# A change to a kernel

A Trainium2 kernel in raw Bass. Each change is traced through the code before it is run; then its result is given, and at the end why.

## The inputs

The reference program's inputs, by name, type and shape:

~~~text
L0_attn_inputs_embeds: float32 [8, 256, 128]
L0_attn_Wqkv: float32 [12, 384, 128]
L0_attn_bqkv: float32 [12, 384]
L0_attn_Wproj: float32 [12, 128, 128]
L0_attn_bproj: float32 [12, 128]
L0_ffn_q_w: float32 [128, 128]
L0_ffn_k_w: float32 [128, 128]
L0_ffn_v_w: float32 [128, 128]
L0_ffn_out_w: float32 [128, 128]
L0_ffn_gate_w: float32 [128, 128]
L0_ffn_gate_b: float32 [128]
L0_ffn_scale_w: float32 [16, 8]
L0_ffn_n1_g: float32 [128]
L0_ffn_n1_b: float32 [128]
L0_ffn_n2_g: float32 [128]
L0_ffn_n2_b: float32 [128]
L0_ffn_moe_gate_w: float32 [128, 8]
L0_ffn_moe_gate_b: float32 [8]
L0_ffn_w1: float32 [8, 128, 256]
L0_ffn_b1: float32 [8, 256]
L0_ffn_ln_g: float32 [8, 256]
L0_ffn_ln_b: float32 [8, 256]
L0_ffn_w2: float32 [8, 256, 128]
L0_ffn_b2: float32 [8, 128]
L0_ffn_res_scale: float32 [8]
~~~

## The kernel

This version passes the check below. Parts that the changes do not touch are left out, as marked.

~~~python
import numpy as np
import concourse.bass as bass
from concourse import mybir
from concourse.alu_op_type import AluOpType as ALU
from contextlib import ExitStack
fp32 = mybir.dt.float32
bf16 = mybir.dt.bfloat16
u32 = mybir.dt.uint32
ACT = mybir.ActivationFunctionType
AX = mybir.AxisListType
P = 128
B, T, C = 8, 256, 128
TT = T // P
NT = B * TT
L = 12
H = 16
HD = C // H
E, F = 8, 256
FC = F // P
GB = 4
Q4 = 4
QW = P // Q4
EPS = 1e-5
SCALE = float(np.float32(1.0) / np.sqrt(np.float32(HD)))
NS = (NT * P + (E - 1) * (P - 1)) // P
NX = NS + 2
NSLOT = 3
CBQ, CBP, CKT, CVT, CQT, CPT, CQN = 0, 1, 2, 2 + C, 2 + 2 * C, 2 + 3 * C, 2 + 4 * C
CQB = CQN + C
WCOLS = CQB
BQ = C + B
def build(nc, x_d, lw_d, lb_d, fw, consts, out_d):
    ctx = ExitStack()
    with ctx:
        def sb(name, shape, dt=fp32):
            return ctx.enter_context(nc.sbuf_tensor(name, shape, dt))
        def sem(name):
            return ctx.enter_context(nc.semaphore(name))
        X = sb("X", [P, B, TT, C])
        XT = sb("XT", [P, B, T])
        IR = sb("IR", [P, B, C])
        BR = sb("BR", [B, 2, 2 * C])
        KV = sb("KV", [P, 2 * C])
        MEAN = sb("MEAN", [P, B])
        MEAN0 = sb("MEAN0", [P, B])
        MSUM = sb("MSUM", [P, B])
        IDN = sb("IDN", [P, P])
        MASK = sb("MASK", [P, Q4, QW])
        DIAG = sb("DIAG", [B, B])
        AVG = sb("AVG", [P, P])
        arena = sb("ARENA", [P, 10752])
        at = [0]
        def piece(n, *dims):
            v = arena[:, at[0]:at[0] + n]
            at[0] += n
            names = "abcd"[:len(dims)]
            return v.rearrange(f"p ({' '.join(names)}) -> p {' '.join(names)}", **dict(zip(names, dims)))
        G = piece(B * C, B, C)
        RT = piece(B * C, B, C)
        IA = piece(2 * B * C, 2, B, C)
        U = piece(B * C, B, C)
        GV = piece(B * C, B, C)
        MF = piece(B * C, B, C)
        BT = piece(B * BQ, B, BQ)
        V8 = piece(B * C, B, C)
        WL = piece(2 * (WCOLS + B), 2, WCOLS + B)
        at[0] = 0
        HT = piece(NT * P, NT, P)
        QF = piece(NT * P, NT, P)
        QP = piece(3 * NT * P // 2, 3 * NT * P // 2).bitcast(bf16).rearrange("p (s t) -> p s t", s=3)
        KP = piece(3 * NT * P // 2, 3 * NT * P // 2).bitcast(bf16).rearrange("p (s t) -> p s t", s=3)
        KF = HT
        ON = HT
        OTS = sb("OTS", [P, 3, Q4, T])
        VT = sb("VT", [P, NT + TT, H, HD])
        VS = sb("VS", [P, NSLOT, TT, H, QW])
        PT = sb("PT", [P, 4, 2, T])
        STK = sb("STK", [P, 2, NSLOT, H, T], bf16)
        QS, KS = STK[:, 0], STK[:, 1]
        TH = sb("TH", [P, NT, P])
        X2 = sb("X2", [P, NT, C])
        NM = sb("NM", [P, NSLOT, H, TT])
        SHF = sb("SHF", [TT * H // 2, 2, P])
        SH = sb("SH", [TT * H // 2, 2, 3, P], bf16)
        RC = sb("RC", [P, 2, H])
        QW_ = {n: sb(n, [P, C]) for n in ("qw", "kw", "vw", "ow", "gw")}
        SWB = sb("SWB", [P, P])
        SWC = sb("SWC", [P, 1])
        GBH = sb("GBH", [P, 2])
        EM = sb("EM", [P, P])
        ROWS = sb("ROWS", [P, 4, C])
        MG = sb("MG", [P, E])
        ER = sb("ER", [P, 3, E])
        NH = sb("NH", [P, NT])
        ST = sb("ST", [P, NT, 6])
        MV = sb("MV", [P, NT, 2])
        VE = sb("VE", [P, NT])
        RS = sb("RS", [P, NT])
        OT = QF
        late = STK[:].rearrange("p a b c d -> p (a b c d)").bitcast(fp32)
        la = [0]
        def late_piece(n):
            la[0] += n
            return late[:, la[0] - n:la[0]]
        X2T = late_piece(NT * P)
        ACC = late_piece(NT * C).rearrange("p (n c) -> p n c", n=NT)
        XS = late_piece(4 * C).rearrange("p (u k c) -> p u k c", u=2, k=2)
        YS = late_piece(4 * C).rearrange("p (u k c) -> p u k c", u=2, k=2)
        XST = late_piece(4 * P).rearrange("p (u t) -> p u t", u=2)
        HN = late_piece(4 * F).rearrange("p (u k f) -> p u k f", u=2, k=2)
        GT = late_piece(4 * F).rearrange("p (u c t) -> p u c t", u=2, c=FC)
        W1 = sb("W1", [P, E, F])
        W2 = sb("W2", [P, E, FC, C])
        LNW = sb("LNW", [P, 2, FC, E])
# ... lines 115 to 119 left out
        ALF = sb("ALF", [3, 2])
# ... lines 121 to 124 left out
        NB = sb("NB", [P, NT])
        vals = VT[:].rearrange("p n h d -> p (n h d)")
        va = [0]
        def value_piece(n, a, b):
            va[0] += n
            return vals[:, va[0] - n:va[0]].rearrange("p (a b) -> p a b", a=a)
        RT8 = [value_piece(NT * E, NT, E) for n in range(3)]
        OH = value_piece((NT + 1) * E, NT + 1, E)
        BASE = value_piece(NT * E, NT, E)
        UNIT = value_piece(P * 2, 2, P)
        SC_ = value_piece(E * NT + E * E + NX, 1, E * NT + E * E + NX)[:, 0]
        FULL = value_piece(E * NT, E, NT)
        BEFORE = value_piece(E * E, E, E)
        LATER = value_piece(NX * (E - 2), NX, E - 2)
        TILES = SC_[:, 0:E * NT].rearrange("p (e k) -> p e k", e=E)
        LOWER = SC_[:, E * NT:E * NT + E * E].rearrange("p (e d) -> p e d", e=E)
        TILE = SC_[:, E * NT + E * E:]
        NTILE, START = sb("NTILE", [P, E]), sb("START", [P, E])
        SLOT, TEXP = sb("SLOT", [P, NT]), sb("TEXP", [P, NX])
        SLOTI = sb("SLOTI", [P, NT], u32)
        TEXPI = sb("TEXPI", [P, NX], u32)
        R1 = [sb(f"R1_{n}", [P, NT]) for n in range(6)]
        RSC = sb("RSC", [P, NT])
        WS = sb("WS", [P, NT])
        SW = sb("SW", [P, NT])
        PS = ctx.enter_context(nc.psum_tensor("PS", [P, 8, 512], fp32))
        scr = nc.dram_tensor("parts", (2, H, 3, HD, (NT + TT) * P), bf16).ap()
        xs_d = nc.dram_tensor("sorted_x2", (NS * P, C), fp32).ap()
        ys_d = nc.dram_tensor("sorted_outputs", (NS * P, C), fp32).ap()
        scm = nc.dram_tensor("shifts", (NSLOT, 3, H, T), bf16).ap()
        def bank(g, k):
            return PS[:, 4 * g + k, :]
        def batches(ap):
            return ap.rearrange("p (b c) -> p b c", b=GB)
# ... lines 159 to 161 left out
        s_zero = sem("pool_constants_set")
# ... lines 163 to 172 left out
        s_row = sem("mean_keys_values_done")
        s_kv = sem("mean_keys_values_copied")
        s_v8 = sem("mean_values_spread")
        s_qbd = sem("mean_queries_done")
        s_qb = sem("mean_queries_ready")
        s_k = sem("ktv_done")
        s_m = sem("ktv_masked")
        s_r = sem("rt_done")
        s_rt = sem("rt_ready")
# ... lines 182 to 191 left out
        s_stk0 = sem("stack_constants_set")
# ... lines 193 to 203 left out
        s_xtc = sem("x1t_copied")
        s_q = sem("queries_done")
        s_qf = sem("queries_copied")
        s_kd = sem("keys_done")
        s_kf = sem("keys_scaled")
        s_z = sem("query_scale_done")
        s_th = sem("query_scale_tanh")
        s_v = sem("values_done")
        s_vt = sem("values_copied")
        s_qs = sem("queries_scaled")
        s_swb = sem("scale_weights_spread")
        s_q1, s_q1r, s_q2, s_q3 = (sem(f"query_{n}") for n in ("part_1", "rest_1", "part_2", "part_3"))
        s_k1, s_k1r, s_k2, s_k3 = (sem(f"key_{n}") for n in ("part_1", "rest_1", "part_2", "part_3"))
        s_scr = sem("parts_stored")
# ... lines 218 to 255 left out
        s_zf = sem("sorted_rows_cleared")
# ... lines 257 to 283 left out
        NPAIR = NS // 2
        assert NS % 2 == 0 and NPAIR % 2 == 1
        def tile_experts(engine, first, n):
            return nc.values_load_multi_w_load_instructions(
                TEXPI[0:1, bass.ds(first, n)], engines=(engine,), min_val=0, max_val=E - 2,
                skip_runtime_bounds_check_because="it counts E - 2 comparisons")[1]
        def alone(engine, semaphore, value):
            engine.wait_ge(semaphore, value)
            engine.nop(nofuse=True)
        XN = X[:].rearrange("p b t c -> p (b t) c")
        cols = lambda i: slice(4 * P * i, 4 * P * (i + 1))
        flat = lambda ap: ap.rearrange("p a c -> p (a c)")
        XTF = XT[:].rearrange("p b t -> p (b t)")
        SROW = 3 * QW
        KEXP, KMAX = SROW + 3, 2 * QW + HD
        @block.sync
        def _(sp):
# ... lines 301 to 303 left out
            sp.dma_start(IDN[:], consts["ident"]).then_inc(s_const, 16)
            sp.dma_start(MASK[:], consts["mask"]).then_inc(s_const, 16)
            sp.dma_start(DIAG[:], consts["diag"]).then_inc(s_const, 16)
            sp.dma_start(B1F, fw["b1"].broadcast_to([3, E * F])).then_inc(s_eb, 16)
            sp.dma_start(ALF[:], consts["alf"]).then_inc(s_eb, 16)
            sp.dma_start(B2F, fw["b2"].broadcast_to([3, E * C])).then_inc(s_ebp, 16)
            for u in range(2):
                sp.dma_start(WL[:, u, 0:WCOLS], lw_d[u]).then_inc(s_w[u], 16)
                sp.dma_start(BR[:, u, :], lb_d[u:u + 1, :].broadcast_to([B, 2 * C])).then_inc(s_w[u], 16)
            sp.wait_ge(s_vsz, 1)
            sp.dma_start(xs_d.rearrange("(p n) c -> p (n c)", p=P), VS[:].rearrange("p a b c d -> p (a b c d)")[:, 0:NS * C]).then_inc(s_zf, 16)
            with sp.Fori(0, L // 2 - 1) as i:
                for u in range(2):
                    sp.wait_ge(s_mean, 2 * i + u + 2)
                    sp.dma_start(WL[:, u, 0:WCOLS], lw_d[bass.ds(2 * i + u + 2, 1)].rearrange("l p c -> p (l c)")).then_inc(s_w[u], 16)
                    sp.dma_start(BR[:, u, :], lb_d[bass.ds(2 * i + u + 2, 1), :].broadcast_to([B, 2 * C])).then_inc(s_w[u], 16)
            for n, w in QW_.items():
                sp.dma_start(w[:], fw[n]).then_inc(s_wf, 16)
            sp.dma_start(SWC[:], fw["swc"]).then_inc(s_wf, 16)
            sp.dma_start(EM[:], consts["em"]).then_inc(s_wf, 16)
            sp.dma_start(GBH[:, 0:1], fw["gb"]).then_inc(s_we, 16)
            sp.dma_start(ROWS[:], fw["rows"].broadcast_to([P, 4 * C]).rearrange("p (r c) -> p r c", r=4)).then_inc(s_we, 16)
            sp.dma_start(ER[:], fw["er"].broadcast_to([P, 3 * E]).rearrange("p (r c) -> p r c", r=3)).then_inc(s_we, 16)
            sp.dma_start(MG[:], fw["mg"]).then_inc(s_we, 16)
            sp.dma_start(W1[:], fw["w1"]).then_inc(s_we, 16)
            sp.dma_start(W2[:], fw["w2"]).then_inc(s_we, 16)
            sp.dma_start(LNW[:], fw["lnw"]).then_inc(s_we, 16)
            for i in range(4):
                sp.wait_ge(s_q3, i + 1)
                sp.wait_ge(s_k3, i + 1)
                for n, part in enumerate((QP, KP)):
                    for s in range(3):
                        sp.dma_start(scr[n, :, s, :, cols(i)], part[:, s, cols(i)]).then_inc(s_scr, 16)
            for n, part in enumerate((QP, KP)):
                for s in range(3):
                    sp.dma_start(scr[n, :, s, :, B * T:], part[:, s, (B - 1) * T:]).then_inc(s_scr, 16)
            def load_stack(n, slot):
                tok = bass.ds(n * T, T)
                q = scr[0, :, :, :, tok].rearrange("h s d t -> s d h t")
                k = scr[1, :, :, :, tok].rearrange("h s d t -> (s d) h t")
                row = 0
                for part, times in ((0, 3), (1, 2), (2, 1)):
                    for _ in range(times):
                        sp.dma_start(QS[HD * row:HD * (row + 1), slot], q[part]).then_inc(s_stk[slot], 16)
                        row += 1
                row = 0
                for parts in (3, 2, 1):
                    sp.dma_start(KS[HD * row:HD * (row + parts), slot], k[0:HD * parts]).then_inc(s_stk[slot], 16)
                    row += parts
            def load_shift(n, slot, half):
                heads = slice(half * H // 2, (half + 1) * H // 2)
                sp.wait_ge(s_shd, 2 * n + half + 1)
                sp.dma_start(scm[slot, :, heads, :].rearrange("s h (q t) -> (h q) s t", q=TT), SH[:, half]).then_inc(s_shs[half], 16)
                sp.wait_ge(s_shs[half], 16 * (n + 1))
                sp.dma_start(QS[SROW:SROW + 3, slot, heads, :], scm[slot, :, heads, :]).then_inc(s_shl[half], 16)
            sp.wait_ge(s_scr, 16 * 30)
            sp.wait_ge(s_stk0, 3)
            for n in range(NSLOT):
                load_stack(n, n)
            for half in range(2):
                load_shift(0, 0, half)
            def sp_step(i, c, last):
                b = NSLOT * i + c
                if not last and c > 0:
                    sp.wait_ge(s_qk, 16 * b)
                    load_stack(b + 2, (c + 2) % NSLOT)
                if not last:
                    for half in range(2):
                        load_shift(b + 1, (c + 1) % NSLOT, half)
            sp_step(0, 0, False)
            with sp.Fori(0, 2) as i:
                for u in range(3):
                    sp_step(i, 1 + u, False)
            sp.wait_ge(s_vs, NSLOT + 6)
            sp.dma_start(UNIT, consts["unit"].rearrange("p (a b) -> p a b", a=2)).then_inc(s_sc, 16)
            sp.dma_start(SC_, consts["slots"].broadcast_to([P, E * NT + E * E + NX])).then_inc(s_sc, 16)
            sp.wait_ge(s_sct, 16 * NT)
            def load_sorted(m, u):
                if not isinstance(m, int) or m > 1:
                    sp.wait_ge(s_xst, m + 1 - 2)
                sp.dma_start(XS[:, u], xs_d[bass.ds(2 * m * P, 2 * P)].rearrange("(k p) c -> p k c", k=2)).then_inc(s_xs[u], 16)
            def store_outputs(m, u):
                sp.wait_ge(s_yc, m + 1)
                sp.dma_start(ys_d[bass.ds(2 * m * P, 2 * P)].rearrange("(k p) c -> p k c", k=2), YS[:, u]).then_inc(s_ys[u], 16)
# ... lines 388 to 403 left out
        def _(pool):
            nc.gpsimd.memset(B2P[:], 0.0).then_inc(s_ebp, 1)
            nc.gpsimd.memset(VS[:], 0.0).then_inc(s_vsz, 1)
            nc.gpsimd.memset(KV[:], 0.0).then_inc(s_zero, 1)
            nc.gpsimd.memset(V8[:], 0.0).then_inc(s_zero, 1)
            pool.wait_ge(s_const, 64)
            nc.gpsimd.tensor_copy(RT[:], IDN[:].unsqueeze(1).broadcast_to([P, B, C])).then_inc(s_zero, 1)
            nc.gpsimd.tensor_copy(IA[:, 1], IDN[:].unsqueeze(1).broadcast_to([P, B, C])).then_inc(s_zero, 1)
            with pool.Fori(0, L) as l:
                pool.wait_ge(s_kv, l + 1)
                nc.gpsimd.tensor_tensor(V8[0:B], KV[0:B, C:].unsqueeze(1).broadcast_to([B, B, C]),
                                        DIAG[:].unsqueeze(2).broadcast_to([B, B, C]), ALU.mult).then_inc(s_v8, 1)
            nc.gpsimd.memset(NH[:], -0.5).then_inc(s_stk0, 1)
            nc.gpsimd.memset(VT[:, NT:], 0.0).then_inc(s_stk0, 1)
            pool.wait_ge(s_zf, 16)
            nc.gpsimd.memset(VS[:, :, :, :, HD:HD + 1], 1.0).then_inc(s_zero, 1)
            pool.wait_ge(s_zero, 6)
            nc.gpsimd.memset(STK[:].bitcast(u32), 0).then_inc(s_zero, 1)
            pool.wait_ge(s_zero, 7)
            nc.gpsimd.memset(KS[SROW:SROW + 3], 1.0).then_inc(s_stk0, 1)
            pool.wait_ge(s_stk0, 3)
            def rstd(i):
                t = slice(4 * i, 4 * i + 4)
                pool.wait_ge(s_mv, i + 1)
                nc.gpsimd.tensor_scalar(VE[:, t], MV[:, t, 1], EPS, None, ALU.add).then_inc(s_ve, 1)
                pool.wait_ge(s_ve, i + 1)
                nc.gpsimd.tensor_tensor(RS[:, t], VE[:, t], NH[:, t], ALU.pow).then_inc(s_rs, 1)
            for i in range(4):
                rstd(i)
            for i in range(4):
                k, c = flat(KF)[:, cols(i)], cols(i)
                pool.wait_ge(s_k1, i + 1)
                nc.gpsimd.tensor_tensor(k, k, KP[:, 0, c], ALU.subtract).then_inc(s_k1r, 1)
            for i in range(4):
                k, c = flat(KF)[:, cols(i)], cols(i)
                pool.wait_ge(s_k2, i + 1)
                nc.gpsimd.tensor_tensor(KP[:, 2, c], k, KP[:, 1, c], ALU.subtract).then_inc(s_k3, 1)
            def batch_values(b, slot):
                nc.gpsimd.tensor_copy(VS[:, slot, :, :, 0:HD], VT[:, bass.ds(b * TT, TT)]).then_inc(s_vs, 1)
            def shift_parts(n, half, first=False):
                m = 2 * n + half
                pool.wait_ge(s_shb, m + 1)
                if not first:
                    alone(pool, s_shs[half], 16 * n)
                else:
                    pool.wait_ge(s_vs, NSLOT)
                nc.gpsimd.tensor_copy(SH[:, half, 1], SHF[:, half]).then_inc(s_shc, 1)
                pool.wait_ge(s_shc, m + 1)
                nc.gpsimd.tensor_tensor(SH[:, half, 2], SHF[:, half], SH[:, half, 1], ALU.subtract).then_inc(s_shd, 1)
            pool.wait_ge(s_vt, 4)
            for b in range(NSLOT):
                batch_values(b, b)
            for half in range(2):
                shift_parts(0, half, True)
            def pool_step(i, c):
                b = NSLOT * i + c
                if c > 0:
                    pool.wait_ge(s_pv, 8 * b)
                    alone(pool, s_shd, 2 * b + 2)
                    batch_values(b + 2, (c + 2) % NSLOT)
                    pool.wait_ge(s_vs, b + 3)
                for half in range(2):
                    shift_parts(b + 1, half)
# ... lines 467 to 481 left out
            def hidden_rstd(m, u):
                alone(pool, s_mv2, m + 1)
                nc.gpsimd.tensor_scalar(VE2[:, u], MV2[:, u, :, 1], EPS, None, ALU.add).then_inc(s_ve2, 1)
                alone(pool, s_ve2, m + 1)
                nc.gpsimd.tensor_tensor(RS2[:, u], VE2[:, u], NH[:, 0:2], ALU.pow).then_inc(s_rs2, 1)
# ... lines 487 to 490 left out
            def gather(i):
                for n in range(4 * i, 4 * i + 4):
                    nc.gpsimd.indirect_dma_start(ACC[:, n, :], None, ys_d, bass.IndirectOffsetOnAxis(SLOTI[:, n:n + 1], 0)).then_inc(s_got[i], 16)
            def late_rstd(r, i):
                t = slice(4 * i, 4 * i + 4)
                pool.wait_ge(s_mv, 4 * r + i + 1)
                nc.gpsimd.tensor_scalar(VE[:, t], MV[:, t, 1], EPS, None, ALU.add).then_inc(s_ve, 1)
                pool.wait_ge(s_ve, 4 * r + i + 1)
                nc.gpsimd.tensor_tensor(RS[:, t], VE[:, t], NH[:, t], ALU.pow).then_inc(s_rs, 1)
# ... lines 500 to 517 left out
        def _(pe):
# ... lines 519 to 540 left out
            pe.wait_ge(s_xt, 4)
            pe.wait_ge(s_zero, 5)
            with pe.Fori(0, L // 2) as i:
                for u in range(2):
                    l = 2 * i + u
                    W = WL[:, u]
                    pe.wait_ge(s_w[u], 32 * i + 32)
                    pe.wait_ge(s_mean, l + 1)
                    for g in range(2):
# ... lines 550 to 553 left out
                    mm(bank(0, 3)[0:B, 0:2 * C], MEAN[:], W[:, CKT:CKT + 2 * C], start=True, stop=True).then_inc(s_row, 1)
                    mm(bank(1, 3)[:, 0:B], W[:, CQT:CQT + C], MEAN[:], start=True, stop=True).then_inc(s_qbd, 1)
                    pe.wait_ge(s_v8, l + 1)
                    for g in range(2):
                        pe.wait_ge(s_pc, 2 * l + g + 1)
                        for q in range(Q4):
# ... lines 560 to 564 left out
                    for g in range(2):
                        if g == 0:
                            pe.wait_ge(s_kv, l + 1)
                        else:
                            pe.wait_ge(s_qb, l + 1)
                        pe.wait_ge(s_rt, 2 * l + g + 1)
                        for b in range(GB):
                            n = GB * g + b
                            last = mm(bank(g, 3)[:, b * C:(b + 1) * C], IA[:, 1 - u, n, :], RT[:, n, :], start=True, stop=True)
                        last.then_inc(s_r, 1)
                    for g in range(2):
                        pe.wait_ge(s_m, 2 * l + g + 1)
                        for b in range(GB):
                            o = (b % 2) * BQ
# ... lines 579 to 623 left out
            for i in range(4):
                pe.wait_ge(s_xtc, i + 1)
                mm(PS[:, 4 + i, :], QW_["qw"][:], XTF[:, cols(i)], start=True, stop=True).then_inc(s_q, 1)
                mm(PS[:, i, :], QW_["kw"][:], XTF[:, cols(i)], start=True, stop=True).then_inc(s_kd, 1)
            pe.wait_ge(s_swb, 1)
            for i in range(4):
                pe.wait_ge(s_qf, i + 1)
                mm(PS[:, 4 + i, :], SWB[:], flat(QF)[:, cols(i)], start=True, stop=True).then_inc(s_z, 1)
            for i in range(4):
                pe.wait_ge(s_kf, i + 1)
                for k in range(4):
                    last = mm(PS[:, i, k * P:(k + 1) * P], XTF[:, (4 * i + k) * P:(4 * i + k + 1) * P], QW_["vw"][:], start=True, stop=True)
                last.then_inc(s_v, 1)
            def max_scores(M, j, slot, loaded):
                pe.wait_ge(s_stk[slot], 144 * loaded)
                if M is not None:
                    pe.wait_ge(s_max, M - 1)
                for k in range(4):
                    h = 4 * (j // 2) + k
                    last = mm(PS[:, 2 * (j % 2) + k // 2, (k % 2) * T:(k % 2 + 1) * T],
                              QS[0:KMAX, slot, h, (j % 2) * P:(j % 2 + 1) * P], KS[0:KMAX, slot, h, :], start=True, stop=True)
                last.then_inc(s_mxd, 1)
            def shift_rows(n, half, slot):
                pe.wait_ge(s_max, 8 * n + 4 * half + 4)
                nm = NM[:, slot, half * H // 2:(half + 1) * H // 2, :].rearrange("p h q -> p (h q)")
                nc.tensor.transpose(PS[0:H, 7, 0:P], nm, IDN[:]).then_inc(s_mt, 1)
            def pv(b, j, slot, first):
                if j == 0:
                    pe.wait_ge(s_vs, b + 1)
                pe.wait_ge(s_exp, 16 * b + 2 * j + 2)
                if j % 2 == 0 and not (first and j == 0):
                    pe.wait_ge(s_ot, 4 * b + j // 2)
                for k in range(4):
                    last = mm(PS[QW * k:QW * (k + 1), 6, 0:T], VS[:, slot, j % 2, 4 * (j // 2) + k, :],
                              PT[:, (2 * j + k // 2) % 4, k % 2, :], start=j % 2 == 0, stop=j % 2 == 1)
                last.then_inc(s_pv, 1)
            def out_tokens(b, qt, slot):
                pe.wait_ge(s_ot, 4 * b + 4)
                for g in range(Q4):
                    last = nc.tensor.transpose(PS[:, 7, g * P:(g + 1) * P], OTS[:, slot, g, qt * P:(qt + 1) * P], IDN[:])
                last.then_inc(s_tr, 1)
            for j in range(8):
                max_scores(j if j > 1 else None, j, 0, 1)
                if j == 5:
                    pe.wait_ge(s_vt, 4)
# ... lines 669 to 750 left out
            def turn_x(h, u):
                pe.wait_ge(s_xs[u], 16 * h + 16)
                for k in range(2):
                    last = nc.tensor.transpose(PS[:, 4 + u, k * P:(k + 1) * P], XS[:, u, k], IDN[:])
                last.then_inc(s_xst, 1)
            def hidden(m, u, x):
                pe.wait_ge(s_xsc, m + 1)
                for k in range(2):
                    out = PS[:, u, k * F:(k + 1) * F]
                    mm(out, ONE3[:], B1P[:, bass.ds(x[k] * F, F)], start=True, stop=False)
                    last = mm(out, XST[:, u, k * P:(k + 1) * P], W1[:, bass.ds(x[k], 1), :].rearrange("p o f -> p (o f)"),
                              start=False, stop=True)
                last.then_inc(s_h1, 1)
            def turn_hidden(m, u):
                pe.wait_ge(s_nrm, m + 1)
                for c in range(FC):
                    for k in range(2):
                        last = nc.tensor.transpose(PS[:, 2 + u, (2 * c + k) * P:(2 * c + k + 1) * P], HN[:, u, k, c * P:(c + 1) * P], IDN[:])
                last.then_inc(s_td, 1)
            def output(m, u, x):
                pe.wait_ge(s_gl, m + 1)
                for k in range(2):
                    out = PS[:, 6 + u, k * C:(k + 1) * C]
                    mm(out, ONE3[:], B2P[:, bass.ds(x[k] * C, C)], start=True, stop=False)
                    for c in range(FC):
                        last = mm(out, GT[:, u, c, k * P:(k + 1) * P], W2[:, bass.ds(x[k], 1), c, :].rearrange("p o c -> p (o c)"),
                                  start=False, stop=c == FC - 1)
                last.then_inc(s_y, 1)
# ... lines 779 to 805 left out
        def _(act):
# ... lines 807 to 813 left out
            with act.Fori(0, L) as l:
# ... lines 815 to 824 left out
                for g in range(2):
                    act.wait_ge(s_u, 2 * l + g + 1)
                    copy(U[:, GB * g:GB * (g + 1), :], batches(bank(g, 3))).then_inc(s_uc, 1)
            pe_bias = lambda i: MSUM[:, 2 * i:2 * i + 1]
            act.wait_ge(s_ms, 1)
# ... lines 830 to 835 left out
            for i in range(4):
                act.wait_ge(s_x1t, i + 1)
                copy(XTF[:, cols(i)], PS[:, i, :]).then_inc(s_xtc, 1)
            for i in range(4):
                act.wait_ge(s_kd, i + 1)
                nc.scalar.activation(flat(KF)[:, cols(i)], PS[:, i, :], ACT.Copy, scale=SCALE).then_inc(s_kf, 1)
            for i in range(4):
                act.wait_ge(s_kf, i + 1)
                copy(KP[:, 0, cols(i)], flat(KF)[:, cols(i)]).then_inc(s_k1, 1)
                act.wait_ge(s_z, i + 1)
                nc.scalar.activation(flat(TH[:])[:, cols(i)], PS[:, 4 + i, :], ACT.Tanh, scale=0.5).then_inc(s_th, 1)
            for i in range(4):
                act.wait_ge(s_qs, i + 1)
                copy(QP[:, 0, cols(i)], flat(QF)[:, cols(i)]).then_inc(s_q1, 1)
                act.wait_ge(s_k1r, i + 1)
                copy(KP[:, 1, cols(i)], flat(KF)[:, cols(i)]).then_inc(s_k2, 1)
            for i in range(4):
                act.wait_ge(s_q1r, i + 1)
                copy(QP[:, 1, cols(i)], flat(QF)[:, cols(i)]).then_inc(s_q2, 1)
            def copy_out(b, g, slot):
                act.wait_ge(s_pv, 8 * b + 2 * g + 2)
                copy(OTS[:, slot, g, :], PS[:, 6, 0:T]).then_inc(s_ot, 1)
            def act_step(i, c, first=False):
                b, r = NSLOT * i + c, c % NSLOT
# ... lines 860 to 888 left out
            def gelu(m, u, x):
                alone(act, s_td, m + 1)
                for k in range(2):
                    for c in range(FC):
                        o = nc.scalar.activation(GT[:, u, c, k * P:(k + 1) * P], PS[:, 2 + u, (2 * c + k) * P:(2 * c + k + 1) * P], ACT.Gelu,
                                                 scale=LNW[:, 0, c, bass.ds(x[k], 1)], bias=LNW[:, 1, c, bass.ds(x[k], 1)])
                o.then_inc(s_gl, 1)
            def copy_output(h, u, m):
                act.wait_ge(s_ys[u], 16 * h + 16)
                act.wait_ge(s_y, m + 1)
                copy(YS[:, u].rearrange("p k c -> p (k c)"), PS[:, 6 + u, 0:2 * C]).then_inc(s_yc, 1)
# ... lines 900 to 916 left out
        def _(dve):
# ... lines 918 to 933 left out
            for g in range(2):
                dve.wait_ge(s_mrow, g + 1)
                for t in range(TT):
# ... lines 937 to 939 left out
                    tt(xg, xg, batches(bank(g, 0)), ALU.subtract).then_inc(s_xc, 1)
            nc.vector.tensor_copy(MEAN[:], bank(0, 1)[:, 0:B]).then_inc(s_mean, 1)
            nc.vector.tensor_copy(MEAN0[:], bank(0, 1)[:, 0:B]).then_inc(s_zero, 1)
            for g in range(2):
                dve.wait_ge(s_gram, g + 1)
                nc.vector.tensor_copy(G[:, GB * g:GB * (g + 1), :], batches(bank(g, 2))).then_inc(s_g, 1)
            dve.wait_ge(s_zero, 5)
            with dve.Fori(0, L // 2) as i:
                for u in range(2):
                    l = 2 * i + u
                    dve.wait_ge(s_row, l + 1)
                    tt(KV[0:B, :], bank(0, 3)[0:B, 0:2 * C], BR[:, u, :], ALU.add).then_inc(s_kv, 1)
                    dve.wait_ge(s_qbd, l + 1)
                    nc.vector.tensor_scalar(WL[:, u, CQB:CQB + B], bank(1, 3)[:, 0:B], WL[:, u, CBQ:CBQ + 1], None, ALU.add).then_inc(s_qb, 1)
                    for g in range(2):
                        dve.wait_ge(s_k, 2 * l + g + 1)
                        for b in range(GB):
                            o = tt(MF[:, GB * g + b, :].rearrange("p (q j) -> p q j", q=Q4),
                                   bank(g, 2)[:, QW * b:QW * (b + 1)].unsqueeze(1).broadcast_to([P, Q4, QW]),
                                   MASK[:], ALU.mult)
                        o.then_inc(s_m, 1)
                    for g in range(2):
                        dve.wait_ge(s_a, 2 * l + g + 1)
                        tt(IA[:, u, GB * g:GB * (g + 1), :], batches(bank(g, 2)),
                           IDN[:].unsqueeze(1).broadcast_to([P, GB, C]), ALU.add).then_inc(s_ia, 1)
                    for g in range(2):
                        dve.wait_ge(s_ym, 2 * l + g + 1)
# ... lines 967 to 987 left out
            def statistics(src, i, k0):
                for k in range(4):
                    o = nc.vector.bn_stats(ST[:, 4 * i + k, :], src(k))
                o.then_inc(s_st, 1)
                dve.wait_ge(s_st, k0 + i + 1)
                for k in range(4):
                    o = nc.vector.bn_aggr(MV[:, 4 * i + k, :], ST[:, 4 * i + k, :])
                o.then_inc(s_mv, 1)
# ... lines 996 to 1005 left out
            for i in range(4):
                dve.wait_ge(s_q, i + 1)
                nc.vector.tensor_copy(flat(QF)[:, cols(i)], PS[:, 4 + i, :]).then_inc(s_qf, 1)
            for i in range(4):
                q = flat(QF)[:, cols(i)]
                dve.wait_ge(s_v, i + 1)
                nc.vector.tensor_copy(VT[:, 4 * i:4 * i + 4].rearrange("p n h d -> p (n h d)"), PS[:, i, :]).then_inc(s_vt, 1)
                dve.wait_ge(s_th, i + 1)
                nc.vector.scalar_tensor_tensor(q, flat(TH[:])[:, cols(i)], 1.0, q, ALU.add, ALU.mult).then_inc(s_qs, 1)
            for i in range(4):
                q = flat(QF)[:, cols(i)]
                dve.wait_ge(s_q1, i + 1)
                tt(q, q, QP[:, 0, cols(i)], ALU.subtract).then_inc(s_q1r, 1)
            for i in range(4):
                dve.wait_ge(s_q2, i + 1)
                tt(QP[:, 2, cols(i)], flat(QF)[:, cols(i)], QP[:, 1, cols(i)], ALU.subtract).then_inc(s_q3, 1)
            def take_max(M, j, slot):
                dve.wait_ge(s_mxd, M + 1)
                g = 4 * (j // 2)
                nc.vector.tensor_reduce(NM[:, slot, g:g + 4, j % 2],
                                        PS[:, 2 * (j % 2):2 * (j % 2) + 2, :].rearrange("p k (h t) -> p (k h) t", h=2),
                                        AX.X, ALU.max, negate=True).then_inc(s_max, 1)
            def shift_part(n, half, first=False):
                m = 2 * n + half
                dve.wait_ge(s_mt, m + 1)
                if not first:
                    dve.wait_ge(s_shs[half], 16 * n)
                nc.vector.tensor_copy(SH[:, half, 0], PS[0:H, 7, 0:P]).then_inc(s_sha, 1)
                dve.wait_ge(s_sha, m + 1)
                tt(SHF[:, half], PS[0:H, 7, 0:P], SH[:, half, 0], ALU.subtract).then_inc(s_shb, 1)
            def normalise(b, qt):
                dve.wait_ge(s_tr, 2 * b + qt + 1)
                o = PS[:, 7, :].rearrange("p (h d) -> p h d", d=QW)
                nc.vector.reciprocal(RC[:, qt, :], o[:, :, HD]).then_inc(s_rc, 1)
                dve.wait_ge(s_rc, 2 * b + qt + 1)
                tt(ON[:, bass.ds(2 * b + qt, 1), :].rearrange("p o (h d) -> p (o h) d", d=HD), o[:, :, 0:HD],
                   RC[:, qt, :].unsqueeze(2).broadcast_to([P, H, HD]), ALU.mult).then_inc(s_on, 1)
# ... lines 1043 to 1096 left out
            def link(ins):
                chain[0] += 1
                ins.then_inc(s_rch, 1)
                dve.wait_ge(s_rch, chain[0])
# ... lines 1101 to 1146 left out
            def copy_x(m, u):
                dve.wait_ge(s_xst, m + 1)
                if not isinstance(m, int) or m > 1:
                    dve.wait_ge(s_h1, m + 1 - 2)
                nc.vector.tensor_copy(XST[:, u], PS[:, 4 + u, 0:2 * P]).then_inc(s_xsc, 1)
            def hidden_statistics(m, u):
                dve.wait_ge(s_h1, m + 1)
                for k in range(2):
                    o = nc.vector.bn_stats(ST2[:, u, k, :], PS[:, u, k * F:(k + 1) * F])
                o.then_inc(s_st2, 1)
                alone(dve, s_st2, m + 1)
                for k in range(2):
                    o = nc.vector.bn_aggr(MV2[:, u, k, :], ST2[:, u, k, :])
                o.then_inc(s_mv2, 1)
            def hidden_normalise(m, u):
                dve.wait_ge(s_rs2, m + 1)
                for k in range(2):
                    o = nc.vector.tensor_scalar(HN[:, u, k, :], PS[:, u, k * F:(k + 1) * F], MV2[:, u, k, 0:1], RS2[:, u, k:k + 1],
                                                ALU.subtract, ALU.mult)
                o.then_inc(s_nrm, 1)
# ... lines 1167 to 1201 left out
def host_consts():
    mask = np.zeros((P, Q4, QW), np.float32)
    for i in range(P):
        q = i // QW
        a = (i % QW) // HD * HD
        mask[i, q, a:a + HD] = SCALE
    return {"avg": np.full((P, P), 1.0 / T, np.float32), "ident": np.eye(P, dtype=np.float32), "mask": mask,
            "diag": (np.eye(B) * T).astype(np.float32),
            "alf": np.array([[0, 0], [-1, 0], [-1, -1]], np.float32),
            "unit": np.concatenate([np.triu(np.ones((P, P)), 1), np.ones((P, P))], axis=1).astype(np.float32),
            "slots": np.concatenate([np.tile(P * np.arange(NT), E), np.tril(np.ones((E, E)), -1).reshape(-1), np.arange(NX)])[None].astype(np.float32),
            "em": np.kron(np.eye(H), np.ones((HD, HD))).astype(np.float32)}
def layer_pack(Wqkv, bqkv, Wproj, bproj):
    t = lambda a: np.swapaxes(a, 1, 2)
    Wq, Wk, Wv = Wqkv[:, :C], Wqkv[:, C:2 * C], Wqkv[:, 2 * C:]
    lw = np.ascontiguousarray(np.concatenate([bqkv[:, :C, None], bproj[:, :, None], t(Wk), t(Wv), t(Wq), t(Wproj), Wq], axis=2))
    return lw, np.ascontiguousarray(bqkv[:, C:])
def kernel(**inputs):
# ... lines 1220 to 1240 left out
    aps = {k[3:]: nc.dram_tensor(k, v.shape, mybir.dt.from_np(v.dtype), kind="ExternalInput").ap() for k, v in arrays.items()}
    out = nc.dram_tensor("out", (B, T, C), fp32, kind="ExternalOutput").ap()
# ... lines 1243 to 1246 left out
~~~

## The check

Each version is built for the chip and then run in the instruction-level simulator with its race detector on. The run must end, and the outputs must be finite and agree with the reference within bounds. A version can fail by a data race, a semaphore race, a deadlock, NaN or inf, wrong values, a read of memory that it has not written, or a refusal by the build. The simulator fills memory that was never written with NaN and refuses most reads of bytes that still belong to an earlier tile.

## Change 1, to the kernel above

~~~diff
--- before.py
+++ after.py
@@ -214,7 +214,7 @@
         s_swb = sem("scale_weights_spread")
         s_q1, s_q1r, s_q2, s_q3 = (sem(f"query_{n}") for n in ("part_1", "rest_1", "part_2", "part_3"))
         s_k1, s_k1r, s_k2, s_k3 = (sem(f"key_{n}") for n in ("part_1", "rest_1", "part_2", "part_3"))
-        s_scr = sem("parts_stored")
+        s_scr = [sem(f"parts_stored_{u}") for u in range(2)]
         s_stk = [sem(f"stack_loaded_{u}") for u in range(NSLOT)]
         s_mxd = sem("max_scores_done")
         s_max = sem("maxima_taken")
@@ -312,6 +312,9 @@
                 sp.dma_start(BR[:, u, :], lb_d[u:u + 1, :].broadcast_to([B, 2 * C])).then_inc(s_w[u], 16)
             sp.wait_ge(s_vsz, 1)
             sp.dma_start(xs_d.rearrange("(p n) c -> p (n c)", p=P), VS[:].rearrange("p a b c d -> p (a b c d)")[:, 0:NS * C]).then_inc(s_zf, 16)
+            for n in range(2):
+                sp.dma_start(scr[n, :, :, :, B * T:].rearrange("h s d t -> (h s d) t").rearrange("(p r) t -> p r t", r=3),
+                             VS[:].rearrange("p a b c d -> p (a b c d)").bitcast(bf16)[:, 0:3 * T].rearrange("p (r t) -> p r t", r=3)).then_inc(s_zf, 16)
             with sp.Fori(0, L // 2 - 1) as i:
                 for u in range(2):
                     sp.wait_ge(s_mean, 2 * i + u + 2)
@@ -328,15 +331,13 @@
             sp.dma_start(W1[:], fw["w1"]).then_inc(s_we, 16)
             sp.dma_start(W2[:], fw["w2"]).then_inc(s_we, 16)
             sp.dma_start(LNW[:], fw["lnw"]).then_inc(s_we, 16)
-            for i in range(4):
-                sp.wait_ge(s_q3, i + 1)
-                sp.wait_ge(s_k3, i + 1)
+            def store_parts(half):
+                sp.wait_ge(s_q3, 2 * half + 2)
+                sp.wait_ge(s_k3, 2 * half + 2)
+                t = slice(half * B // 2 * T, (half + 1) * B // 2 * T)
                 for n, part in enumerate((QP, KP)):
-                    for s in range(3):
-                        sp.dma_start(scr[n, :, s, :, cols(i)], part[:, s, cols(i)]).then_inc(s_scr, 16)
-            for n, part in enumerate((QP, KP)):
-                for s in range(3):
-                    sp.dma_start(scr[n, :, s, :, B * T:], part[:, s, (B - 1) * T:]).then_inc(s_scr, 16)
+                    for r in range(3):
+                        sp.dma_start(scr[n, :, r, :, t], part[:, r, t]).then_inc(s_scr[half], 16)
             def load_stack(n, slot):
                 tok = bass.ds(n * T, T)
                 q = scr[0, :, :, :, tok].rearrange("h s d t -> s d h t")
@@ -356,10 +357,14 @@
                 sp.dma_start(scm[slot, :, heads, :].rearrange("s h (q t) -> (h q) s t", q=TT), SH[:, half]).then_inc(s_shs[half], 16)
                 sp.wait_ge(s_shs[half], 16 * (n + 1))
                 sp.dma_start(QS[SROW:SROW + 3, slot, heads, :], scm[slot, :, heads, :]).then_inc(s_shl[half], 16)
-            sp.wait_ge(s_scr, 16 * 30)
-            sp.wait_ge(s_stk0, 3)
-            for n in range(NSLOT):
+            store_parts(0)
+            sp.wait_ge(s_stk0, 5)
+            sp.wait_ge(s_scr[0], 16 * 6)
+            load_stack(0, 0)
+            store_parts(1)
+            for n in range(1, NSLOT):
                 load_stack(n, n)
+            sp.wait_ge(s_scr[1], 16 * 6)
             for half in range(2):
                 load_shift(0, 0, half)
             def sp_step(i, c, last):
@@ -409,19 +414,14 @@
             pool.wait_ge(s_const, 64)
             nc.gpsimd.tensor_copy(RT[:], IDN[:].unsqueeze(1).broadcast_to([P, B, C])).then_inc(s_zero, 1)
             nc.gpsimd.tensor_copy(IA[:, 1], IDN[:].unsqueeze(1).broadcast_to([P, B, C])).then_inc(s_zero, 1)
-            with pool.Fori(0, L) as l:
-                pool.wait_ge(s_kv, l + 1)
-                nc.gpsimd.tensor_tensor(V8[0:B], KV[0:B, C:].unsqueeze(1).broadcast_to([B, B, C]),
-                                        DIAG[:].unsqueeze(2).broadcast_to([B, B, C]), ALU.mult).then_inc(s_v8, 1)
             nc.gpsimd.memset(NH[:], -0.5).then_inc(s_stk0, 1)
             nc.gpsimd.memset(VT[:, NT:], 0.0).then_inc(s_stk0, 1)
-            pool.wait_ge(s_zf, 16)
-            nc.gpsimd.memset(VS[:, :, :, :, HD:HD + 1], 1.0).then_inc(s_zero, 1)
-            pool.wait_ge(s_zero, 6)
-            nc.gpsimd.memset(STK[:].bitcast(u32), 0).then_inc(s_zero, 1)
-            pool.wait_ge(s_zero, 7)
+            nc.gpsimd.memset(STK[:].bitcast(u32), 0).then_inc(s_stk0, 1)
+            pool.wait_ge(s_zf, 48)
+            nc.gpsimd.memset(VS[:, :, :, :, HD:HD + 1], 1.0).then_inc(s_stk0, 1)
+            pool.wait_ge(s_stk0, 4)
             nc.gpsimd.memset(KS[SROW:SROW + 3], 1.0).then_inc(s_stk0, 1)
-            pool.wait_ge(s_stk0, 3)
+            pool.wait_ge(s_stk0, 5)
             def rstd(i):
                 t = slice(4 * i, 4 * i + 4)
                 pool.wait_ge(s_mv, i + 1)
@@ -430,14 +430,15 @@
                 nc.gpsimd.tensor_tensor(RS[:, t], VE[:, t], NH[:, t], ALU.pow).then_inc(s_rs, 1)
             for i in range(4):
                 rstd(i)
-            for i in range(4):
-                k, c = flat(KF)[:, cols(i)], cols(i)
-                pool.wait_ge(s_k1, i + 1)
-                nc.gpsimd.tensor_tensor(k, k, KP[:, 0, c], ALU.subtract).then_inc(s_k1r, 1)
-            for i in range(4):
-                k, c = flat(KF)[:, cols(i)], cols(i)
-                pool.wait_ge(s_k2, i + 1)
-                nc.gpsimd.tensor_tensor(KP[:, 2, c], k, KP[:, 1, c], ALU.subtract).then_inc(s_k3, 1)
+            for half in range(2):
+                for i in (2 * half, 2 * half + 1):
+                    k, c = flat(KF)[:, cols(i)], cols(i)
+                    pool.wait_ge(s_k1, i + 1)
+                    nc.gpsimd.tensor_tensor(k, k, KP[:, 0, c], ALU.subtract).then_inc(s_k1r, 1)
+                for i in (2 * half, 2 * half + 1):
+                    k, c = flat(KF)[:, cols(i)], cols(i)
+                    pool.wait_ge(s_k2, i + 1)
+                    nc.gpsimd.tensor_tensor(KP[:, 2, c], k, KP[:, 1, c], ALU.subtract).then_inc(s_k3, 1)
             def batch_values(b, slot):
                 nc.gpsimd.tensor_copy(VS[:, slot, :, :, 0:HD], VT[:, bass.ds(b * TT, TT)]).then_inc(s_vs, 1)
             def shift_parts(n, half, first=False):
@@ -540,38 +541,39 @@
                 last.then_inc(s_xct, 1)
             pe.wait_ge(s_xt, 4)
             pe.wait_ge(s_zero, 5)
+            def rt_product(l, u, g):
+                if g == 0:
+                    pe.wait_ge(s_kv, l + 1)
+                else:
+                    pe.wait_ge(s_qb, l + 1)
+                pe.wait_ge(s_rt, 2 * l + g + 1)
+                for n in range(GB * g, GB * (g + 1)):
+                    last = mm(bank(g, 3)[:, (n % GB) * C:(n % GB + 1) * C], IA[:, 1 - u, n, :], RT[:, n, :], start=True, stop=True)
+                last.then_inc(s_r, 1)
             with pe.Fori(0, L // 2) as i:
                 for u in range(2):
                     l = 2 * i + u
                     W = WL[:, u]
                     pe.wait_ge(s_w[u], 32 * i + 32)
                     pe.wait_ge(s_mean, l + 1)
+                    mm(bank(0, 3)[0:B, 0:2 * C], MEAN[:], W[:, CKT:CKT + 2 * C], start=True, stop=True).then_inc(s_row, 1)
+                    mm(bank(1, 3)[:, 0:B], W[:, CQT:CQT + C], MEAN[:], start=True, stop=True).then_inc(s_qbd, 1)
                     for g in range(2):
                         pe.wait_ge(s_g, 2 * l + g + 1)
                         for b in range(GB):
                             last = mm(bank(g, 0)[:, b * C:(b + 1) * C], G[:, GB * g + b, :], W[:, CVT:CVT + C], start=True, stop=True)
                         last.then_inc(s_p, 1)
-                    mm(bank(0, 3)[0:B, 0:2 * C], MEAN[:], W[:, CKT:CKT + 2 * C], start=True, stop=True).then_inc(s_row, 1)
-                    mm(bank(1, 3)[:, 0:B], W[:, CQT:CQT + C], MEAN[:], start=True, stop=True).then_inc(s_qbd, 1)
-                    pe.wait_ge(s_v8, l + 1)
+                    rt_product(l, u, 0)
                     for g in range(2):
                         pe.wait_ge(s_pc, 2 * l + g + 1)
+                        pe.wait_ge(s_v8, 2 * l + g + 1)
                         for q in range(Q4):
                             quad = slice(QW * q, QW * (q + 1))
                             out = bank(g, 2)[quad, 0:GB * QW].rearrange("p (b j) -> p b j", b=GB)
                             mm(out, W[:, CKT + QW * q:CKT + QW * (q + 1)], GV[:, GB * g:GB * (g + 1), quad], start=True, stop=False)
                             last = mm(out, KV[:, quad], V8[:, GB * g:GB * (g + 1), quad], start=False, stop=True)
                         last.then_inc(s_k, 1)
-                    for g in range(2):
-                        if g == 0:
-                            pe.wait_ge(s_kv, l + 1)
-                        else:
-                            pe.wait_ge(s_qb, l + 1)
-                        pe.wait_ge(s_rt, 2 * l + g + 1)
-                        for b in range(GB):
-                            n = GB * g + b
-                            last = mm(bank(g, 3)[:, b * C:(b + 1) * C], IA[:, 1 - u, n, :], RT[:, n, :], start=True, stop=True)
-                        last.then_inc(s_r, 1)
+                    rt_product(l, u, 1)
                     for g in range(2):
                         pe.wait_ge(s_m, 2 * l + g + 1)
                         for b in range(GB):
@@ -621,14 +623,16 @@
                     last = nc.tensor.transpose(PS[:, i, k * P:(k + 1) * P], XN[:, 4 * i + k, :], IDN[:])
                 last.then_inc(s_x1t, 1)
             pe.wait_ge(s_wf, 16 * 7)
-            for i in range(4):
-                pe.wait_ge(s_xtc, i + 1)
-                mm(PS[:, 4 + i, :], QW_["qw"][:], XTF[:, cols(i)], start=True, stop=True).then_inc(s_q, 1)
-                mm(PS[:, i, :], QW_["kw"][:], XTF[:, cols(i)], start=True, stop=True).then_inc(s_kd, 1)
-            pe.wait_ge(s_swb, 1)
-            for i in range(4):
-                pe.wait_ge(s_qf, i + 1)
-                mm(PS[:, 4 + i, :], SWB[:], flat(QF)[:, cols(i)], start=True, stop=True).then_inc(s_z, 1)
+            for half in range(2):
+                for i in (2 * half, 2 * half + 1):
+                    pe.wait_ge(s_xtc, i + 1)
+                    mm(PS[:, 4 + i, :], QW_["qw"][:], XTF[:, cols(i)], start=True, stop=True).then_inc(s_q, 1)
+                    mm(PS[:, i, :], QW_["kw"][:], XTF[:, cols(i)], start=True, stop=True).then_inc(s_kd, 1)
+                if half == 0:
+                    pe.wait_ge(s_swb, 1)
+                for i in (2 * half, 2 * half + 1):
+                    pe.wait_ge(s_qf, i + 1)
+                    mm(PS[:, 4 + i, :], SWB[:], flat(QF)[:, cols(i)], start=True, stop=True).then_inc(s_z, 1)
             for i in range(4):
                 pe.wait_ge(s_kf, i + 1)
                 for k in range(4):
@@ -836,22 +840,25 @@
             for i in range(4):
                 act.wait_ge(s_x1t, i + 1)
                 copy(XTF[:, cols(i)], PS[:, i, :]).then_inc(s_xtc, 1)
-            for i in range(4):
-                act.wait_ge(s_kd, i + 1)
-                nc.scalar.activation(flat(KF)[:, cols(i)], PS[:, i, :], ACT.Copy, scale=SCALE).then_inc(s_kf, 1)
-            for i in range(4):
-                act.wait_ge(s_kf, i + 1)
-                copy(KP[:, 0, cols(i)], flat(KF)[:, cols(i)]).then_inc(s_k1, 1)
-                act.wait_ge(s_z, i + 1)
-                nc.scalar.activation(flat(TH[:])[:, cols(i)], PS[:, 4 + i, :], ACT.Tanh, scale=0.5).then_inc(s_th, 1)
-            for i in range(4):
-                act.wait_ge(s_qs, i + 1)
-                copy(QP[:, 0, cols(i)], flat(QF)[:, cols(i)]).then_inc(s_q1, 1)
-                act.wait_ge(s_k1r, i + 1)
-                copy(KP[:, 1, cols(i)], flat(KF)[:, cols(i)]).then_inc(s_k2, 1)
-            for i in range(4):
-                act.wait_ge(s_q1r, i + 1)
-                copy(QP[:, 1, cols(i)], flat(QF)[:, cols(i)]).then_inc(s_q2, 1)
+            for half in range(2):
+                two = (2 * half, 2 * half + 1)
+                for i in two:
+                    act.wait_ge(s_kd, i + 1)
+                    nc.scalar.activation(flat(KF)[:, cols(i)], PS[:, i, :], ACT.Copy, scale=SCALE).then_inc(s_kf, 1)
+                for i in two:
+                    act.wait_ge(s_kf, i + 1)
+                    copy(KP[:, 0, cols(i)], flat(KF)[:, cols(i)]).then_inc(s_k1, 1)
+                for i in two:
+                    act.wait_ge(s_z, i + 1)
+                    nc.scalar.activation(flat(TH[:])[:, cols(i)], PS[:, 4 + i, :], ACT.Tanh, scale=0.5).then_inc(s_th, 1)
+                for i in two:
+                    act.wait_ge(s_k1r, i + 1)
+                    copy(KP[:, 1, cols(i)], flat(KF)[:, cols(i)]).then_inc(s_k2, 1)
+                    act.wait_ge(s_qs, i + 1)
+                    copy(QP[:, 0, cols(i)], flat(QF)[:, cols(i)]).then_inc(s_q1, 1)
+                for i in two:
+                    act.wait_ge(s_q1r, i + 1)
+                    copy(QP[:, 1, cols(i)], flat(QF)[:, cols(i)]).then_inc(s_q2, 1)
             def copy_out(b, g, slot):
                 act.wait_ge(s_pv, 8 * b + 2 * g + 2)
                 copy(OTS[:, slot, g, :], PS[:, 6, 0:T]).then_inc(s_ot, 1)
@@ -951,13 +958,15 @@
                     tt(KV[0:B, :], bank(0, 3)[0:B, 0:2 * C], BR[:, u, :], ALU.add).then_inc(s_kv, 1)
                     dve.wait_ge(s_qbd, l + 1)
                     nc.vector.tensor_scalar(WL[:, u, CQB:CQB + B], bank(1, 3)[:, 0:B], WL[:, u, CBQ:CBQ + 1], None, ALU.add).then_inc(s_qb, 1)
+                    dve.wait_ge(s_kv, l + 1)
+                    for g in range(2):
+                        tt(V8[0:B, GB * g:GB * (g + 1)], KV[0:B, C:].unsqueeze(1).broadcast_to([B, GB, C]),
+                           DIAG[:, GB * g:GB * (g + 1)].unsqueeze(2).broadcast_to([B, GB, C]), ALU.mult).then_inc(s_v8, 1)
                     for g in range(2):
                         dve.wait_ge(s_k, 2 * l + g + 1)
-                        for b in range(GB):
-                            o = tt(MF[:, GB * g + b, :].rearrange("p (q j) -> p q j", q=Q4),
-                                   bank(g, 2)[:, QW * b:QW * (b + 1)].unsqueeze(1).broadcast_to([P, Q4, QW]),
-                                   MASK[:], ALU.mult)
-                        o.then_inc(s_m, 1)
+                        tt(MF[:, GB * g:GB * (g + 1), :].rearrange("p b (q j) -> p b q j", q=Q4),
+                           bank(g, 2)[:, 0:GB * QW].rearrange("p (b j) -> p b j", b=GB).unsqueeze(2).broadcast_to([P, GB, Q4, QW]),
+                           MASK[:].unsqueeze(1).broadcast_to([P, GB, Q4, QW]), ALU.mult).then_inc(s_m, 1)
                     for g in range(2):
                         dve.wait_ge(s_a, 2 * l + g + 1)
                         tt(IA[:, u, GB * g:GB * (g + 1), :], batches(bank(g, 2)),
@@ -1003,22 +1012,25 @@
                     o = nc.vector.tensor_scalar(XN[:, n, :], PS[:, 4 + i, k * P:(k + 1) * P], MV[:, n, 0:1], RS[:, n:n + 1],
                                                 ALU.subtract, ALU.mult)
                 o.then_inc(s_x1, 1)
-            for i in range(4):
-                dve.wait_ge(s_q, i + 1)
-                nc.vector.tensor_copy(flat(QF)[:, cols(i)], PS[:, 4 + i, :]).then_inc(s_qf, 1)
-            for i in range(4):
-                q = flat(QF)[:, cols(i)]
+            for half in range(2):
+                two = (2 * half, 2 * half + 1)
+                for i in two:
+                    dve.wait_ge(s_q, i + 1)
+                    nc.vector.tensor_copy(flat(QF)[:, cols(i)], PS[:, 4 + i, :]).then_inc(s_qf, 1)
+                for i in two:
+                    q = flat(QF)[:, cols(i)]
+                    dve.wait_ge(s_th, i + 1)
+                    nc.vector.scalar_tensor_tensor(q, flat(TH[:])[:, cols(i)], 1.0, q, ALU.add, ALU.mult).then_inc(s_qs, 1)
+                for i in two:
+                    q = flat(QF)[:, cols(i)]
+                    dve.wait_ge(s_q1, i + 1)
+                    tt(q, q, QP[:, 0, cols(i)], ALU.subtract).then_inc(s_q1r, 1)
+                for i in two:
+                    dve.wait_ge(s_q2, i + 1)
+                    tt(QP[:, 2, cols(i)], flat(QF)[:, cols(i)], QP[:, 1, cols(i)], ALU.subtract).then_inc(s_q3, 1)
+            for i in range(4):
                 dve.wait_ge(s_v, i + 1)
                 nc.vector.tensor_copy(VT[:, 4 * i:4 * i + 4].rearrange("p n h d -> p (n h d)"), PS[:, i, :]).then_inc(s_vt, 1)
-                dve.wait_ge(s_th, i + 1)
-                nc.vector.scalar_tensor_tensor(q, flat(TH[:])[:, cols(i)], 1.0, q, ALU.add, ALU.mult).then_inc(s_qs, 1)
-            for i in range(4):
-                q = flat(QF)[:, cols(i)]
-                dve.wait_ge(s_q1, i + 1)
-                tt(q, q, QP[:, 0, cols(i)], ALU.subtract).then_inc(s_q1r, 1)
-            for i in range(4):
-                dve.wait_ge(s_q2, i + 1)
-                tt(QP[:, 2, cols(i)], flat(QF)[:, cols(i)], QP[:, 1, cols(i)], ALU.subtract).then_inc(s_q3, 1)
             def take_max(M, j, slot):
                 dve.wait_ge(s_mxd, M + 1)
                 g = 4 * (j // 2)
~~~

### Trace

1. Diff, in order.
 - `s_scr` becomes two semaphores.
 - SP adds two DMAs from zeroed `VS` into `scr[n,...,B*T:]`, on `s_zf`.
 - `store_parts(half)` replaces the four-part stores and the pad stores.
 - `load_stack(0, 0)` moves ahead of `store_parts(1)`.
 - Pool loses the `V8` loop. The `STK` and `VS` ones memsets now count on `s_stk0`, which reaches 5.
 - Pool key parts run by halves.
 - PE layer loop: row and query products go first, and `rt_product` is split around the key products. `s_v8` now counts per group.
 - PE, Act and DVE query/key tail: by halves. DVE's `VT` copies move to the end.
 - DVE layer loop: computes `V8`, and one 4-D multiply fills `MF`.

2. Pad DMAs. The destination has 16*3*8 = 384 rows of 256, split as 128 by 3. The source is 3072 fp32 per partition, or 6144 bf16, of which 0:768 is taken as 3 by 256. The shapes agree. The bytes are zero after `s_vsz` 1. The next write to `VS` is the ones memset, after `pool.wait_ge(s_zf, 48)`, which is all three DMAs. SP reads the pad only as batch 8, after `s_stk0` 5, which follows that wait. Zero queries and keys give finite scores.

3. Setup counts. `s_stk0` gets NH, VT, STK and VS ones = 4, then KS = 5. The waits are 4 and 5, both full totals when they are met. `s_zero` gets KV, V8, RT and IA from Pool and MEAN0 from DVE, 5 in all. The printed waits on PE and DVE ask for 5.

4. DVE's `V8`. Is `KV` read back on the same engine too early? `dve.wait_ge(s_kv, l + 1)` precedes the read, as the Trainium skill's "VectorE: DVE Perf Modes" requires for a same-engine read after write. Does DIAG have a writer ahead? `s_zero` 5 needs Pool's copies, which follow `s_const` 64. Is `V8` overwritten under PE? In layer l-1 DVE has waited `s_k` up to 2(l-1)+2 before it gets here. At l=0 the two increments give 1 and 2, and PE waits 1 and 2; at l=5 it waits 11 and 12; at l=11, 23 and 24. Both inputs start at partition 0.

5. `MF` multiply. The output is [P,4,4,32]. The PSUM input has steps 32, 0, 1 and the mask 0, 32, 1. There are three free dimensions and one PSUM input. One `s_m` increment per group remains.

6. PE layer order. The row product writes bank 3 and `rt_product(l, u, 0)` rewrites it after `s_kv`. The query product writes bank 7 and `rt_product(l, u, 1)` rewrites it after `s_qb`. The earlier tenant is `U`'s product, read by Act with `s_uc`. PE's consuming lines in the layer are left out, as are the `s_rt` increments, so these are not settled here. `s_kv` comes from DVE right after `s_row`, so the earlier `rt_product` makes no visible cycle.

7. Halved stores. `store_parts(0)` covers tokens 0:1024 and waits `s_q3` 2 and `s_k3` 2; half 1 covers 1024:2048 and waits 4. Parts 0 and 1 are covered because DVE waits `s_q1` and `s_q2`, and Pool waits `s_k1` and `s_k2`. Stacks 0, 1 and 2 read tokens 0:768, all stored by `s_scr[0]` 96. Stack 3 is loaded after `s_scr[1]` 96. The scratch reads are ordered.

8. Cross-engine waits by half. Half 0: Act waits `s_kd` 1, 2, then `s_z` 1, 2, which need `s_qf` 1, 2 from DVE. DVE waits `s_th`, and Act then waits `s_k1r`, which Pool gives after `s_k1`. `s_qs`, `s_q1`, `s_q1r`, `s_q2` and `s_q3` follow in turn. Half 1 repeats with 3 and 4. No cycle appears. The producer of `s_swb` is not printed.

9. What does an early stack release on PE? After the tail, PE writes the value products with `mm(PS[:, i, k * P:(k + 1) * P], ...)` into banks 0 to 3. The only reader is DVE's `nc.vector.tensor_copy(VT[...], PS[:, i, :]).then_inc(s_vt, 1)`. PE then enters `for j in range(8): max_scores(j if j > 1 else None, j, 0, 1)`.

10. For j=0, `M` is None, so the sole wait is `pe.wait_ge(s_stk[slot], 144 * loaded)` = 144. The nine DMAs of `load_stack(0, 0)` give exactly that. The call writes `PS[:, 2 * (j % 2) + k // 2, ...]`, banks 0 and 1. For j=1 the same wait stands, and banks 2 and 3 are written. `s_vt` 4 is waited only under `if j == 5`, after call 5.

11. What closed this before? The stack load waited `s_scr` 480, which needed `s_q3` 4. On DVE every `VT` copy stood in an earlier loop than the `s_q3` operations, so `s_stk[0]` 144 implied all four copies. The order was carried through SP.

12. Now `load_stack(0, 0)` needs `s_scr[0]` 96, hence `s_q3` 2 and `s_k3` 2. DVE makes `s_q3` 2 at the end of half 0. Still ahead of it are all of half 1 and then the four waits `dve.wait_ge(s_v, i + 1)` with their copies. Does any other PE wait imply a copy? The PE value loop waits `s_kf` 4, given by Act at the start of half 1. PE's half 1 waits `s_xtc` 4 and `s_qf` 4; the latter comes from DVE's query copies, also before the `VT` copies. `s_stk0` 5 comes from Pool setup. None reaches `s_vt`.

13. So PE's write of banks 0 and 1 at j=0 is unordered with DVE's reads of them, and likewise banks 2 and 3 at j=1. For j=2, `s_max` 1 does come after the copies on DVE, but j=0 and j=1 have passed by then. The Trainium skill's "PSUM — Partial Sum Buffer" says two engines on one bank and quadrant at once raise an error, and that semaphores must guard PSUM by bank. Here, overwritten values could also enter `VT`.

14. Could DMA latency hide it? It may keep the times apart in one run, but no semaphore orders the pair, which is what a race detector looks for.

15. Weighing: the stores, the pad, `V8` and the counts hold on the printed lines. The left-out `s_rt` and `s_uc` lines remain a small unknown. The unordered reuse of banks 0 to 3 follows from printed lines alone and is present on every schedule. The forecast is a data race between `max_scores` for j=0 or 1 and the moved `VT` copies.

Verdict before the run: it fails with a data race (chance of passing: 5 in 100).

### Result

The version failed with a data race.

~~~text
PsumBankConflict: PSUM bank conflict (core 0): PE WRITE(PS) and the earlier DVE READ(PS) both use PSUM bank 0, partitions 0-31, and nothing orders them: the earlier instruction is DVE instruction #238 and engine PE is only synchronized with DVE instructions through #231.
Prior Instruction I-3852 : DVE TensorCopy wait:S[values_done]>=1 out=[dt.float32@VT_set:[[2304, 128], [1, 512]]] in=[dt.float32@PS_set:[[4096, 128], [1, 512]]]  update:S[values_copied]++1
Current Instruction I-1197 :  PE Matmult wait:S[stack_loaded_0]>=144 out=[dt.float32@PS_set:[[4096, 128], [1, 256]]] in=[dt.bfloat16@STK_set+12288:[[24576, 72], [1, 256]], dt.bfloat16@STK_set:[[24576, 72], [1, 128]]] start_tensor_calc=True stop_tensor_calc=True tile_size=(128, 128) tile_position=(0, 0) 
~~~

## Trying a fix

Step 13, resting on step 12, found it. I-1197 is `max_scores` j=0, released by `stack_loaded_0` 144; I-3852 is DVE's i=0 `VT` copy from bank 0, counted on `values_copied`. PE must wait `s_vt` 2 before j=0 and 4 before j=1, leaving the early stack load intact.

~~~diff
--- before.py
+++ after.py
@@ -668,4 +668,6 @@
                 last.then_inc(s_tr, 1)
             for j in range(8):
+                if j < 2:
+                    pe.wait_ge(s_vt, 2 * j + 2)
                 max_scores(j if j > 1 else None, j, 0, 1)
                 if j == 5:
~~~

The copies count in order i=0 to 3, so `s_vt` 2 covers banks 0 and 1, and 4 covers banks 2 and 3, before each first write. No cycle arises: all four value products precede this loop, and DVE's half 1 needs no maximum. `s_vt` 4 also follows every tanh read of banks 4 to 7. `ON` reuses `KF` only behind the shift load, which needs both stored halves. Left-out later consumers remain the risk. Chance of passing: 88 in 100.

The patched version passed the check.

The pass confirms that the counts 2 and 4, placed by bank pair, close the fault without a cycle; the patched version was not run on a chip. It is a cure and keeps the early stack load. It gives up any overlap of the first scores with DVE's half 1, since the `VT` copies come after it. The older wait under `if j == 5` is now redundant. The forecast's line on `ON` and `KF` rests partly on left-out consumers of the shift load.

## Why change 1 failed

The deciding rule, a semaphore between two engines on one bank and quadrant, comes from the Trainium skill's "PSUM — Partial Sum Buffer". Before the change, the full `s_scr` count protected these lines through `s_q3` 4. A chip can be harmed too: an overlap raises an error and corrupts reads, and an early score would put wrong values into `VT`. How often the times would meet was not measured.

The trace in hindsight. Steps 10 to 12 decided it, and they hold. The message names only the bank 0 pair of j=0; the pair of j=1 on banks 2 and 3 follows from the code, and was not run separately. Step 6 rested on left-out `s_rt` and `s_uc` lines, and step 8 left the producer of `s_swb` open. The patched version keeps those lines unchanged, so its pass settles both doubts for the simulator.

To carry over. When a load is released earlier, or PSUM copies are moved later on their engine, list every order that the old wait carried through third engines. For each first write that reuses a bank, name the wait, or the chain of waits, that implies the last access of every other engine to that bank in the same quadrants.
